# Tokenizer: three-deep ring for the sine features and their bf16 halves, with the high-part matmuls issued ahead of the low-part ones

A Trainium2 kernel in raw Bass, reviewed for correctness before it was run.

## The reference

~~~python
import numpy as np
import jax
import jax.numpy as jnp
def _softmax(x, axis=-1):
    return jax.nn.softmax(x, axis=axis)
def _gelu(x):
    return jax.nn.gelu(x, approximate=True)
def _silu(x):
    return jax.nn.silu(x)
def _sigmoid(x):
    return jax.nn.sigmoid(x)
def _layernorm(x, axis=-1, eps=1e-05):
    m = jnp.mean(x, axis=axis, keepdims=True)
    v = jnp.var(x, axis=axis, keepdims=True)
    return (x - m) / jnp.sqrt(v + eps)
def _scatter_add(tgt, idx, src, axis=0):
    return tgt.at[idx].add(src)
def _segment_sum(src, seg, n):
    return jax.ops.segment_sum(src, seg, n)
kernel_name = 'mk_early_fusion_d1_tok_img768_r4_9acc3d'
def setup_inputs(seed: int=0):
    np.random.seed(seed)
    _w = jnp.asarray
    def _rec_inputs():
        import jax
        import jax.numpy as jnp
        _rk = jax.random.key(seed)
        x = 1.64766e-05 + 1.00005 * jax.random.normal(jax.random.fold_in(_rk, 1), (8, 3, 512, 192), jnp.float32)
        txt = -0.000331106 + 0.408041 * jax.random.normal(jax.random.fold_in(_rk, 2), (8, 128, 192), jnp.float32)
        return (x, txt)
    x, txt = _rec_inputs()
    def _L0_tok_setup():
        import jax, jax.numpy as jnp
        import numpy as np
        NUM_BANDS = 6
        D_MODEL = 192
        B, N = (2, 512)
        IN_FEATURES = 3 * NUM_BANDS * 2 * D_MODEL
        key = jax.random.key(seed)
        k_xyz, k_w = jax.random.split(key)
        xyz = jax.random.normal(k_xyz, (B, 3, N, D_MODEL), dtype=jnp.float32)
        freq_bands = 2.0 ** jnp.linspace(0.0, NUM_BANDS - 1, NUM_BANDS).astype(jnp.float32)
        bound = 1.0 / np.sqrt(IN_FEATURES)
        W = jax.random.uniform(k_w, (D_MODEL, IN_FEATURES), dtype=jnp.float32, minval=-bound, maxval=bound)
        return {'xyz': xyz, 'freq_bands': freq_bands, 'W': W}
    _L0_tok_all = _L0_tok_setup()
    _L0_tok_in = {k: v for k, v in _L0_tok_all.items() if k in ('freq_bands', 'W')}
    del _L0_tok_all
    def _L0_attn_setup():
        import jax, jax.numpy as jnp
        import numpy as np
        DIM, HEADS, DH, G = (192, 12, 64, 4)
        INNER = HEADS * DH
        B, N = (8, 1024)
        LN_EPS = 1e-05
        def _ln(x, g, b):
            m = x.mean(-1, keepdims=True)
            v = ((x - m) ** 2).mean(-1, keepdims=True)
            return (x - m) * jax.lax.rsqrt(v + LN_EPS) * g + b
        def _phi(x):
            return jnp.concatenate([jax.nn.relu(x), jax.nn.relu(-x)], axis=-1)
        key = jax.random.key(seed)
        ks = jax.random.split(key, 12)
        s = 0.02
        return {'x': jax.random.normal(ks[0], (B, N, DIM), jnp.float32), 'Wk': jax.random.normal(ks[1], (DIM, INNER), jnp.float32) * s, 'Wv': jax.random.normal(ks[2], (DIM, INNER), jnp.float32) * s, 'Wq': jax.random.normal(ks[3], (G, DIM, INNER), jnp.float32) * s, 'Wt': jax.random.normal(ks[4], (G, DH, DH), jnp.float32) * s, 'bt': jax.random.normal(ks[5], (G, DH), jnp.float32) * s, 'gt': jnp.ones((G, DH), jnp.float32), 'betat': jnp.zeros((G, DH), jnp.float32), 'Wf': jax.random.normal(ks[6], (G * INNER, INNER), jnp.float32) * s, 'bf': jax.random.normal(ks[7], (INNER,), jnp.float32) * s, 'gf': jnp.ones((INNER,), jnp.float32), 'betaf': jnp.zeros((INNER,), jnp.float32), 'Wo': jax.random.normal(ks[8], (INNER, DIM), jnp.float32) * s, 'bo': jax.random.normal(ks[9], (DIM,), jnp.float32) * s}
    _L0_attn_all = _L0_attn_setup()
    _L0_attn_in = {k: v for k, v in _L0_attn_all.items() if k in ('Wk', 'Wv', 'Wq', 'Wt', 'bt', 'gt', 'betat', 'Wf', 'bf', 'gf', 'betaf', 'Wo', 'bo')}
    del _L0_attn_all
    def _L0_ffn_setup():
        import jax, jax.numpy as jnp
        import numpy as np
        EPS = 1e-06
        def l2_normalize(x, axis):
            norm = jnp.sqrt(jnp.square(x).sum(axis=axis, keepdims=True))
            return x * (1.0 / (norm + EPS))
        key = jax.random.key(seed)
        ks = jax.random.split(key, 8)
        b, m, d = (32, 256, 192)
        n, p = (8, 4)
        h = d // 8
        X = jax.random.normal(ks[0], (b, m, d), dtype=jnp.float32)
        std_slot = float(np.sqrt(2.0 / (d + n * p)))
        slot_params = jax.random.normal(ks[1], (d, n, p), dtype=jnp.float32) * std_slot
        scale = jnp.ones((), dtype=jnp.float32)
        W_down = jax.random.normal(ks[2], (n, d, h), dtype=jnp.float32) * float(np.sqrt(1.0 / d))
        b_down = jnp.zeros((n, h), dtype=jnp.float32)
        W_up = jax.random.normal(ks[3], (n, h, d), dtype=jnp.float32) * float(np.sqrt(1.0 / h))
        b_up = jnp.zeros((n, d), dtype=jnp.float32)
        return {'X': X, 'slot_params': slot_params, 'scale': scale, 'W_down': W_down, 'b_down': b_down, 'W_up': W_up, 'b_up': b_up}
    _L0_ffn_all = _L0_ffn_setup()
    _L0_ffn_in = {k: v for k, v in _L0_ffn_all.items() if k in ('slot_params', 'scale', 'W_down', 'b_down', 'W_up', 'b_up')}
    del _L0_ffn_all
    return {'x': x, 'txt': txt, 'L0_tok_freq_bands': _L0_tok_in['freq_bands'], 'L0_tok_W': _L0_tok_in['W'], 'L0_attn_Wk': _L0_attn_in['Wk'], 'L0_attn_Wv': _L0_attn_in['Wv'], 'L0_attn_Wq': _L0_attn_in['Wq'], 'L0_attn_Wt': _L0_attn_in['Wt'], 'L0_attn_bt': _L0_attn_in['bt'], 'L0_attn_gt': _L0_attn_in['gt'], 'L0_attn_betat': _L0_attn_in['betat'], 'L0_attn_Wf': _L0_attn_in['Wf'], 'L0_attn_bf': _L0_attn_in['bf'], 'L0_attn_gf': _L0_attn_in['gf'], 'L0_attn_betaf': _L0_attn_in['betaf'], 'L0_attn_Wo': _L0_attn_in['Wo'], 'L0_attn_bo': _L0_attn_in['bo'], 'L0_ffn_slot_params': _L0_ffn_in['slot_params'], 'L0_ffn_scale': _L0_ffn_in['scale'], 'L0_ffn_W_down': _L0_ffn_in['W_down'], 'L0_ffn_b_down': _L0_ffn_in['b_down'], 'L0_ffn_W_up': _L0_ffn_in['W_up'], 'L0_ffn_b_up': _L0_ffn_in['b_up']}
def reference(x, txt, L0_tok_freq_bands, L0_tok_W, L0_attn_Wk, L0_attn_Wv, L0_attn_Wq, L0_attn_Wt, L0_attn_bt, L0_attn_gt, L0_attn_betat, L0_attn_Wf, L0_attn_bf, L0_attn_gf, L0_attn_betaf, L0_attn_Wo, L0_attn_bo, L0_ffn_slot_params, L0_ffn_scale, L0_ffn_W_down, L0_ffn_b_down, L0_ffn_W_up, L0_ffn_b_up):
    import jax
    import jax.numpy as jnp
    def _L0_tok_ref(xyz, freq_bands, W):
        import jax, jax.numpy as jnp
        import numpy as np
        NUM_BANDS = 6
        D_MODEL = 192
        B, N = (2, 512)
        IN_FEATURES = 3 * NUM_BANDS * 2 * D_MODEL
        b, c, n, d = xyz.shape
        xb = 2.0 * jnp.pi * xyz[..., None] * freq_bands
        feat = jnp.concatenate([jnp.sin(xb), jnp.cos(xb)], axis=-1)
        feat = feat.reshape(b, n, -1)
        return jnp.einsum('bnf,of->bno', feat, W)
    def _L0_attn_ref(x, Wk, Wv, Wq, Wt, bt, gt, betat, Wf, bf, gf, betaf, Wo, bo):
        import jax, jax.numpy as jnp
        import numpy as np
        DIM, HEADS, DH, G = (192, 12, 64, 4)
        INNER = HEADS * DH
        B, N = (8, 1024)
        LN_EPS = 1e-05
        def _ln(x, g, b):
            m = x.mean(-1, keepdims=True)
            v = ((x - m) ** 2).mean(-1, keepdims=True)
            return (x - m) * jax.lax.rsqrt(v + LN_EPS) * g + b
        def _phi(x):
            return jnp.concatenate([jax.nn.relu(x), jax.nn.relu(-x)], axis=-1)
        b, n, _ = x.shape
        k = (x @ Wk).reshape(b, n, HEADS, DH).transpose(0, 2, 1, 3)
        v = (x @ Wv).reshape(b, n, HEADS, DH).transpose(0, 2, 1, 3)
        q = jnp.einsum('bnd,gde->gbne', x, Wq).reshape(G, b, n, HEADS, DH)
        q = q.transpose(0, 1, 3, 2, 4)
        q = jnp.einsum('gbhnd,gde->gbhne', q, Wt) + bt[:, None, None, None, :]
        q = jax.nn.gelu(q, approximate=False)
        q = _ln(q, gt[:, None, None, None, :], betat[:, None, None, None, :])
        qf = _phi(q) / jnp.sqrt(jnp.float32(2 * DH))
        kf = _phi(k)
        kv = jnp.einsum('bhnd,bhnm->bhdm', kf, v)
        out = jnp.einsum('gbhnd,bhdm->gbhnm', qf, kv)
        ksum = kf.sum(axis=2)
        norm = jnp.einsum('gbhnd,bhd->gbhn', qf, ksum)
        out = out / (norm[..., None] + 1e-06)
        out = out.transpose(1, 3, 0, 2, 4).reshape(b, n, G * INNER)
        fused = jax.nn.gelu(_ln(out @ Wf + bf, gf, betaf), approximate=False)
        return fused @ Wo + bo
    def _L0_ffn_ref(X, slot_params, scale, W_down, b_down, W_up, b_up):
        import jax, jax.numpy as jnp
        import numpy as np
        EPS = 1e-06
        def l2_normalize(x, axis):
            norm = jnp.sqrt(jnp.square(x).sum(axis=axis, keepdims=True))
            return x * (1.0 / (norm + EPS))
        b, m, d = X.shape
        _, n, p = slot_params.shape
        Xn = l2_normalize(X, axis=-1)
        sp = l2_normalize(slot_params, axis=1) * scale
        logits = jnp.einsum('bmd,dnp->bmnp', Xn, sp)
        D = jax.nn.softmax(logits, axis=1)
        C = jax.nn.softmax(logits.reshape(b, m, n * p), axis=2).reshape(b, m, n, p)
        X_tilde = jnp.einsum('bmd,bmnp->bnpd', Xn, D)
        H = jax.nn.gelu(jnp.einsum('bnpd,ndh->bnph', X_tilde, W_down) + b_down[None, :, None, :], approximate=False)
        Y_tilde = jnp.einsum('bnph,nhd->bnpd', H, W_up) + b_up[None, :, None, :]
        Y = jnp.einsum('bnpd,bmnp->bmd', Y_tilde, C)
        return Y
    h = _L0_tok_ref(x, L0_tok_freq_bands, L0_tok_W)
    h = jnp.concatenate([h, txt], axis=1)
    h = h + _L0_attn_ref(_layernorm(h, axis=-1), L0_attn_Wk, L0_attn_Wv, L0_attn_Wq, L0_attn_Wt, L0_attn_bt, L0_attn_gt, L0_attn_betat, L0_attn_Wf, L0_attn_bf, L0_attn_gf, L0_attn_betaf, L0_attn_Wo, L0_attn_bo)
    h = h + _L0_ffn_ref(_layernorm(h, axis=-1), L0_ffn_slot_params, L0_ffn_scale, L0_ffn_W_down, L0_ffn_b_down, L0_ffn_W_up, L0_ffn_b_up)
    return h
_drawn_inputs = setup_inputs
def setup_inputs(seed=0):
    import zlib
    import numpy as np
    out = dict(_drawn_inputs(seed))
    spreads = {'L0_attn_gt': (1.0, 0.553),
     'L0_attn_betat': (0.0, 0.492),
     'L0_attn_gf': (1.0, 0.2),
     'L0_attn_betaf': (0.0, 0.1),
     'L0_ffn_b_down': (0.0, 0.1),
     'L0_ffn_b_up': (0.0, 0.1)}
    factors = {'L0_ffn_slot_params': 4.677, 'L0_ffn_W_down': 3.955}
    for name, (base, spread) in spreads.items():
        noise = np.random.default_rng([zlib.crc32(name.encode()), seed]).standard_normal(out[name].shape)
        drawn = base * np.exp(spread * noise) if base else spread * noise
        out[name] = jnp.asarray(drawn.astype(out[name].dtype))
    for name, factor in factors.items():
        out[name] = (out[name] * factor).astype(out[name].dtype)
    return out
~~~

## The kernel before

This version passed the check below.

Parts that the change does not touch are left out, as marked.

~~~python
from contextlib import ExitStack
import concourse.bass as bass
from concourse import mybir
F32 = mybir.dt.float32
I32 = mybir.dt.int32
BF16 = mybir.dt.bfloat16
ALU = mybir.AluOpType
ACT = mybir.ActivationFunctionType
AX_X = mybir.AxisListType.X
P = 128
BATCH, NIMG, NTXT, DIM = 8, 512, 128, 192
NTOK = NIMG + NTXT
TPB = NTOK // P
TILES = BATCH * TPB
TAIL = DIM - P
BANDS = 6
COORDS = 3 * DIM
FEATS = COORDS * 2 * BANDS
FULL = COORDS // P
SLOTS = 2 * FULL + 1
HALF = 256
ROUND = 1.5 * 2.0 ** 23
SIGN_BIT = -2 ** 31
TWO_PI = 6.283185307179586
HEADS, DH, G = 12, 64, 4
INNER = HEADS * DH
GH = G * HEADS
QCOLS = G * INNER
KVW = DH + 1
LN_EPS = 1e-5
NORM_EPS = 1e-6 * (2 * DH) ** 0.5
EXPERTS, SLOTP, HID = 8, 4, DIM // 8
NP_ = EXPERTS * SLOTP
L2_EPS = 1e-6
def tokenizer(nc, x, txt, bands, tok_w, h, ident):
    with ExitStack() as ctx:
        def sb(name, shape, dt):
            return ctx.enter_context(nc.sbuf_tensor(name, shape, dt))
        def sem(name):
            return ctx.enter_context(nc.semaphore(name))
        w_hi = sb("w_hi", [P, BANDS, SLOTS, DIM], BF16)
        w_lo = sb("w_lo", [P, BANDS, SLOTS, DIM], BF16)
        w_f = sb("w_f", [P, BANDS, SLOTS, DIM], F32)
        fr = sb("fr", [P, BANDS], F32)
        NCH = FULL + 1
        DVE_LO = 1
        xt = sb("xt", [P, 2, NCH, HALF], F32)
        quarter = sb("quarter", [P, 1], F32)
        near = sb("near", [P, NCH, HALF], F32)
        turns = sb("turns", [P, 2, SLOTS, HALF], F32)
        feat = sb("feat", [P, 2, SLOTS, HALF], F32)
        f_hi = sb("f_hi", [P, 2, SLOTS, HALF], BF16)
        f_lo = sb("f_lo", [P, 2, SLOTS, HALF], BF16)
        acc = ctx.enter_context(nc.psum_tensor("acc", [P, 2, 2, 512], F32))
        x_in = [sem(f"x_in{i}") for i in range(2)]
        w_in = [sem(f"w_in{i}") for i in range(BANDS)]
        bands_in, txt_in = sem("bands_in"), sem("txt_in")
        zeroed, ident_ready = sem("zeroed"), sem("ident_ready")
        w_hi_ready, w_lo_ready = sem("w_hi_ready"), sem("w_lo_ready")
        shifted = sem("shifted")
        rounded = sem("rounded")
        reduced = sem("reduced")
        cos_ready = sem("cos_ready")
        hi_ready = sem("f_hi_ready")
        sin_ready = sem("sin_ready")
        quarter_ready = sem("quarter_ready")
        lo_v = sem("lo_v")
        lo_p = sem("lo_p")
        multiplied = sem("multiplied")
        h_ready = sem("h_ready")
        STEPS = 2 * BANDS
        with nc.Block() as block:
            @block.sync
            def _(sp):
                def load(b, u):
                    sp.dma_start(xt[:, u], x[b, u]).then_inc(x_in[u], 16)
                sp.dma_start(fr[:, :], bands.partition_broadcast(P)).then_inc(bands_in, 16)
                load(0, 0)
                for i in range(BANDS):
                    sp.dma_start(w_f[:, i], tok_w[:, i]).then_inc(w_in[i], 16)
                    if i == 0:
                        load(0, 1)
                for b in range(BATCH):
                    sp.dma_start(h[:, TPB * b + TPB - 1, :], txt[b]).then_inc(txt_in, 16)
                with sp.Fori(1, BATCH) as b:
                    for u in range(2):
                        sp.wait_ge(reduced, BANDS * (2 * b + u - 1))
                        load(b, u)
                sp.wait_ge(txt_in, 16 * BATCH)
            @block.tensor
            def _(pe):
                def batch(b):
                    for u in range(2):
                        for i in range(BANDS):
                            s = STEPS * b + BANDS * u + i
                            pe.wait_ge(lo_v, s + 1)
                            pe.wait_ge(lo_p, s + 1)
                            if isinstance(b, int) and u == 0:
                                pe.wait_ge(w_lo_ready, i + 1)
                            if i == 0 and not (isinstance(b, int) and b == 0):
                                pe.wait_ge(h_ready, 2 * b + u - 1)
                            for t in range(2):
                                for k in range(SLOTS):
                                    hi = f_hi[:, i % 2, k, t * P:(t + 1) * P]
                                    lo = f_lo[:, i % 2, k, t * P:(t + 1) * P]
                                    out = acc[:, u, t, 0:DIM]
                                    first, end = i == 0 and k == 0, i == BANDS - 1 and k == SLOTS - 1
                                    nc.tensor.matmul(out, hi, w_hi[:, i, k, :], start=first, stop=False)
                                    nc.tensor.matmul(out, hi, w_lo[:, i, k, :], start=False, stop=False)
                                    last = nc.tensor.matmul(out, lo, w_hi[:, i, k, :], start=False, stop=end)
                            last.then_inc(multiplied, 1)
                batch(0)
                with pe.Fori(1, BATCH) as b:
                    batch(b)
            @block.scalar
            def _(act):
                def store_h(b, u):
                    act.wait_ge(multiplied, STEPS * b + BANDS * (u + 1))
                    nc.scalar.activation(h[:, bass.ds(TPB * b + 2 * u, 2), :], acc[:, u, :, 0:DIM],
                                         ACT.Copy).then_inc(h_ready, 1)
                def batch(b, first_batch):
                    for u in range(2):
                        for i in range(BANDS):
                            if first_batch and u == 0:
                                act.wait_ge(w_in[i], 16)
                                nc.scalar.activation(w_hi[:, i], w_f[:, i], ACT.Copy).then_inc(w_hi_ready, 1)
                            s = STEPS * b + BANDS * u + i
                            early = first_batch and u == 0 and i < 2
                            act.wait_ge(cos_ready, s + 1)
                            if not early:
                                act.wait_ge(multiplied, s - 1)
                            nc.scalar.activation(f_hi[:, i % 2, 0:FULL], turns[:, i % 2, 0:FULL], ACT.Sin,
                                                 scale=TWO_PI)
                            nc.scalar.activation(f_hi[:, i % 2, FULL:SLOTS], turns[:, i % 2, FULL:SLOTS], ACT.Sin,
                                                 bias=quarter[:, 0:1], scale=TWO_PI).then_inc(hi_ready, 1)
                            if not early:
                                act.wait_ge(lo_v, s - 1)
                                act.wait_ge(lo_p, s - 1)
                            nc.scalar.activation(feat[:, i % 2, 0:FULL], turns[:, i % 2, 0:FULL], ACT.Sin,
                                                 scale=TWO_PI)
                            nc.scalar.activation(feat[:, i % 2, FULL:SLOTS], turns[:, i % 2, FULL:SLOTS], ACT.Sin,
                                                 bias=quarter[:, 0:1], scale=TWO_PI).then_inc(sin_ready, 1)
                            if i == 2 and not (first_batch and u == 0):
                                store_h(b + u - 1, 1 - u)
                act.wait_ge(quarter_ready, 1)
                batch(0, True)
                with act.Fori(1, BATCH) as b:
                    batch(b, False)
                store_h(BATCH - 1, 1)
            @block.vector
            def _(dve):
                def reduce(b, u, i, first):
                    s = STEPS * b + BANDS * u + i
                    f = fr[:, i:i + 1]
                    if i == 0:
                        dve.wait_ge(x_in[u], 16 * b + 16)
                    if not (first and s == 0):
                        dve.wait_ge(reduced, s)
                    nc.vector.tensor_scalar(near[:, :, :], xt[:, u], f, ROUND, ALU.mult, ALU.add).then_inc(shifted, 1)
                    dve.wait_ge(shifted, s + 1)
                    nc.vector.tensor_scalar(near[:, :, :], near[:, :, :], ROUND, None, ALU.subtract).then_inc(rounded, 1)
                    dve.wait_ge(rounded, s + 1)
                    if not (first and s < 2):
                        dve.wait_ge(sin_ready, s - 1)
                    nc.vector.scalar_tensor_tensor(
                        out=turns[:, i % 2, 0:NCH, :].rearrange("p c n -> p (c n)"),
                        in0=xt[:, u].rearrange("p c n -> p (c n)"), scalar=f,
                        in1=near[:, :, :].rearrange("p c n -> p (c n)"),
                        op0=ALU.mult, op1=ALU.subtract).then_inc(reduced, 1)
                    dve.wait_ge(reduced, s + 1)
                    bits = turns[:, i % 2].bitcast(I32)
                    nc.vector.tensor_scalar(bits[:, NCH:SLOTS, :], bits[:, 0:FULL, :], SIGN_BIT, None, ALU.bitwise_or)
                    nc.vector.tensor_scalar(bits[P - TAIL:P, FULL, :], bits[P - TAIL:P, FULL, :], SIGN_BIT, None,
                                            ALU.bitwise_or)
                    nc.vector.tensor_scalar(turns[0:P - TAIL, i % 2, FULL, :], turns[0:P - TAIL, i % 2, FULL, :],
                                            0.25, None, ALU.subtract).then_inc(cos_ready, 1)
                def split(b, u, i, first):
                    s = STEPS * b + BANDS * u + i
                    dve.wait_ge(sin_ready, s + 1)
                    dve.wait_ge(hi_ready, s + 1)
                    if not (first and s < 2):
                        dve.wait_ge(multiplied, s - 1)
                    nc.vector.tensor_tensor(f_lo[:, i % 2, 0:DVE_LO, :], feat[:, i % 2, 0:DVE_LO, :],
                                            f_hi[:, i % 2, 0:DVE_LO, :], ALU.subtract).then_inc(lo_v, 1)
                def batch(b, first, last_batch):
                    for u in range(2):
                        for i in range(BANDS):
                            if i < BANDS - 1:
                                reduce(b, u, i + 1, first)
                            elif u == 0:
                                reduce(b, 1, 0, first)
                            elif not last_batch:
                                reduce(b + 1, 0, 0, False)
                            split(b, u, i, first)
                dve.wait_ge(bands_in, 16)
                nc.vector.memset(quarter[:, :], TWO_PI / 4).then_inc(quarter_ready, 1)
                reduce(0, 0, 0, True)
                batch(0, True, False)
                with dve.Fori(1, BATCH - 1) as b:
                    batch(b, False, False)
                batch(BATCH - 1, False, True)
            @block.gpsimd
            def _(pool):
                nc.gpsimd.memset(ident[:, :], 0.0).then_inc(zeroed, 1)
                pool.wait_ge(zeroed, 1)
                nc.gpsimd.affine_select(out=ident[:, :], in_=ident[:, :], compare_op=ALU.not_equal, fill=1.0,
                                        base=0, pattern=[[-1, P]], channel_multiplier=1).then_inc(ident_ready, 1)
                def batch(b, first):
                    for u in range(2):
                        for i in range(BANDS):
                            if first and u == 0:
                                pool.wait_ge(w_hi_ready, i + 1)
                                nc.gpsimd.tensor_tensor(w_lo[:, i], w_f[:, i], w_hi[:, i],
                                                        ALU.subtract).then_inc(w_lo_ready, 1)
                            s = STEPS * b + BANDS * u + i
                            pool.wait_ge(sin_ready, s + 1)
                            pool.wait_ge(hi_ready, s + 1)
                            if not (first and s < 2):
                                pool.wait_ge(multiplied, s - 1)
                            nc.gpsimd.tensor_tensor(f_lo[:, i % 2, DVE_LO:SLOTS, :], feat[:, i % 2, DVE_LO:SLOTS, :],
                                                    f_hi[:, i % 2, DVE_LO:SLOTS, :], ALU.subtract).then_inc(lo_p, 1)
                batch(0, True)
                with pool.Fori(1, BATCH) as b:
                    batch(b, False)
def attention_weights(nc, a, w, stats, h, ident):
    with ExitStack() as ctx:
        def sb(name, shape, dt):
            return ctx.enter_context(nc.sbuf_tensor(name, shape, dt))
        def sem(name):
            return ctx.enter_context(nc.semaphore(name))
        kv_f = sb("kv_f", [P, 2, 2 * INNER], F32)
        wq_t = sb("wq_t", [P, G * HEADS // 2, 2 * P], F32)
        wt = sb("wt_diag", [P, G, P], F32)
        bn = sb("bn", [P, 2, 6], F32)
        bias = wq_t[:, 0:QCOLS // (2 * P), :].rearrange("p n c -> p (n c)")
        wo_f = wq_t[:, QCOLS // (2 * P):, :].rearrange("p n c -> p (n c)")[:, 0:INNER // P * DIM].rearrange(
            "p (c d) -> p c d", d=DIM)
        ps_f = ctx.enter_context(nc.psum_tensor("ps_f", [P, 4, 512], F32))
        kv_in, wq_in, wt_in, bias_in, wo_in, small_in = (sem(n) for n in (
            "kv_in", "wq_in", "wt_in", "bias_in", "wo_in", "small_in"))
        halved, folded, fold_hi, fold_lo = sem("halved"), sem("folded"), sem("fold_hi"), sem("fold_lo")
        kv_hi_done, kv_lo_done, wo_hi_done, wo_lo_done = (sem(n) for n in (
            "kv_hi_done", "kv_lo_done", "wo_hi_done", "wo_lo_done"))
        bias_hi, bias_lo, signs_done = sem("bias_hi"), sem("bias_lo"), sem("signs_done")
        bn_done, mean_done, var_done, rstd_done = sem("bn_done"), sem("mean_done"), sem("var_done"), sem("rstd_done")
        eps_set = sem("eps_set")
        LOW = 96
        PAIRS = G * HEADS // 2
        with nc.Block() as block:
# ... lines 250 to 277 left out
            def _(pool):
                nc.gpsimd.memset(w['half'][:, :], -0.5).then_inc(halved, 1)
                nc.gpsimd.memset(w['eps'][:, :], LN_EPS).then_inc(eps_set, 1)
                pool.wait_ge(kv_hi_done, 1)
                nc.gpsimd.tensor_tensor(w['kv_lo'], kv_f[:, :, :], w['kv_hi'], ALU.subtract).then_inc(kv_lo_done, 1)
                pool.wait_ge(mean_done, TILES)
                nc.gpsimd.tensor_scalar(stats[:, :, 1], stats[:, :, 1], 1.0, LN_EPS, ALU.mult, ALU.add).then_inc(var_done, 1)
# ... lines 285 to 300 left out
            def _(dve):
# ... lines 302 to 307 left out
                for u in range(PAIRS):
                    dve.wait_ge(fold_hi, u + 1)
                    cols = slice(u * P, (u + 1) * P)
                    src = ps_f[:, u % 4, 0:2 * P].rearrange("p (n c) -> p n c", n=2)
                    nc.vector.tensor_tensor(w['q_lo'][:, 0, cols], src[:, 0], w['q_hi'][:, 0, cols], ALU.subtract)
                    nc.vector.tensor_tensor(w['q_lo'][0:TAIL, 1, cols], src[0:TAIL, 1], w['q_hi'][0:TAIL, 1, cols],
                                            ALU.subtract).then_inc(fold_lo, 1)
                    for n in range(2 * u, min(2 * u + 2, TILES)):
                        row_stats(n)
                dve.wait_ge(bias_hi, 1)
                nc.vector.tensor_tensor(w['q_lo'][LOW:LOW + 1, 1, :], bias[LOW:LOW + 1, :],
                                        w['q_lo'][LOW:LOW + 1, 1, :], ALU.subtract).then_inc(bias_lo, 1)
                dve.wait_ge(wo_hi_done, 1)
                nc.vector.tensor_tensor(w['wo_lo'][:, :, :], wo_f, w['wo_hi'][:, :, :], ALU.subtract).then_inc(wo_lo_done, 1)
                dve.wait_ge(small_in, 16 * 6)
                for n in ('gt', 'betat'):
                    nc.vector.tensor_scalar(w[n][DH:P, :], w[n][DH:P, :], -1.0, None, ALU.mult).then_inc(signs_done, 1)
def keys_and_values(nc, a, w, kv_hi, kv_lo, stats, h, ident):
    HH = HEADS // 2
    HC = HH * DH
    WF_CHUNKS = QCOLS // P
    PER_BATCH = WF_CHUNKS // BATCH
    with ExitStack() as ctx:
        def sb(name, shape, dt):
            return ctx.enter_context(nc.sbuf_tensor(name, shape, dt))
        def sem(name):
            return ctx.enter_context(nc.semaphore(name))
# ... lines 335 to 343 left out
        ps_x = ctx.enter_context(nc.psum_tensor("ps_x2", [P, 512], F32))
        ps_p = ctx.enter_context(nc.psum_tensor("ps_p", [P, 2, 2, 512], F32))
        ps_kv = ctx.enter_context(nc.psum_tensor("ps_kv", [P, 2, 512], F32))
# ... lines 347 to 354 left out
        with nc.Block() as block:
# ... lines 356 to 366 left out
            def _(pe):
                def turn_x(n):
# ... lines 369 to 374 left out
                    last.then_inc(x_turned, 1)
                def project(n, hf, early):
                    if hf == 0:
                        pe.wait_ge(xh_ready, n + 1)
                        pe.wait_ge(xl_ready, n + 1)
                    if not early:
                        pe.wait_ge(kf_ready, 2 * n + hf - 1)
                        pe.wait_ge(v_lo_ready, 2 * n + hf - 1)
# ... lines 383 to 390 left out
                    last.then_inc(projected, 1)
                def accumulate(b, n, t, hf, first_batch):
                    for s in (kf_hi_ready, kf_lo_ready, v_hi_ready, v_lo_ready):
                        pe.wait_ge(s, 2 * n + hf + 1)
                    if t == 0 and not first_batch:
                        pe.wait_ge(kv_lo_ready, 2 * b - 1 + hf)
                    for j in range(HH):
# ... lines 398 to 405 left out
                    last.then_inc(summed, 1)
                def tile(b, t, first_batch, last_batch):
                    n = TPB * b + t
                    first = first_batch and t == 0
                    project(n, 0, first)
                    if not first:
                        accumulate(b, n - 1, (t - 1) % TPB, 1, first_batch)
                    project(n, 1, first)
                    if not (last_batch and t == TPB - 1):
                        turn_x(n + 1)
                    accumulate(b, n, t, 0, first_batch)
                turn_x(0)
                for t in range(TPB):
# ... lines 419 to 426 left out
            def _(act):
                def move_x(n):
# ... lines 429 to 432 left out
                    nc.scalar.activation(xh[:, :, :], ps_x[:, 0:2 * P].rearrange("p (k n) -> p k n", k=2),
                                         ACT.Copy).then_inc(xh_ready, 1)
                def key_features(n, hf, early):
                    act.wait_ge(projected, 2 * n + hf + 1)
                    if not early:
                        act.wait_ge(kf_hi_ready, 2 * n + hf - 1)
                        act.wait_ge(kf_lo_ready, 2 * n + hf - 1)
                    src = ps_p[:, hf, 0, 0:HC].rearrange("p (h d) -> p h d", h=HH)
                    nc.scalar.activation(kf[:, hf, :, 0, :], src, ACT.Relu)
                    nc.scalar.activation(kf[:, hf, :, 1, :], src, ACT.Relu, scale=-1.0).then_inc(kf_ready, 1)
                    if not early:
                        act.wait_ge(summed, 2 * n + hf - 1)
                    nc.scalar.activation(v_hi[:, hf, :, 0:DH], ps_p[:, hf, 1, 0:HC].rearrange("p (h d) -> p h d", h=HH),
                                         ACT.Copy).then_inc(v_hi_ready, 1)
                def store_kv(b, hf):
                    act.wait_ge(summed, 2 * TPB * b + 2 * (TPB - 1) + hf + 1)
                    nc.scalar.activation(kv_hi[:, b, hf * HH:(hf + 1) * HH, :],
                                         ps_kv[:, hf, 0:HH * KVW].rearrange("p (h d) -> p h d", h=HH),
                                         ACT.Copy).then_inc(kv_hi_ready, 1)
                def batch(b, first, last):
                    for t in range(TPB):
                        n = TPB * b + t
                        early = first and t == 0
                        key_features(n, 0, early)
                        if t == 0 and not first:
                            store_kv(b - 1, 0)
                            store_kv(b - 1, 1)
                        if not (last and t == TPB - 1):
                            move_x(n + 1)
                        key_features(n, 1, early)
                        if t < PER_BATCH:
                            act.wait_ge(wf_in[t], 16 * b + 16)
# ... lines 465 to 475 left out
            def _(dve):
                def normalize(n):
                    if not is0(n):
                        dve.wait_ge(x_turned, n)
                    nc.vector.tensor_scalar(xn[:, 0:DIM], h[:, n, :], stats[:, n, 0:1], stats[:, n, 1:2],
                                            ALU.subtract, ALU.mult)
                    nc.vector.tensor_scalar(xn[:, DIM:2 * P], h[:, n, P:DIM], stats[:, n, 0:1], stats[:, n, 1:2],
                                            ALU.subtract, ALU.mult).then_inc(x_norm, 1)
                def low_x(n):
                    dve.wait_ge(xh_ready, n + 1)
                    nc.vector.tensor_tensor(xl[:, :], ps_x[:, 0:P], xh[:, 0, :], ALU.subtract)
                    nc.vector.tensor_tensor(xh[TAIL:P, 1, :], ps_x[TAIL:P, P:2 * P], xh[TAIL:P, 1, :],
                                            ALU.subtract).then_inc(xl_ready, 1)
                def halves(n, hf, early):
                    dve.wait_ge(kf_ready, 2 * n + hf + 1)
                    if not early:
                        dve.wait_ge(summed, 2 * n + hf - 1)
                    nc.vector.tensor_copy(kf_hi[:, hf], kf[:, hf]).then_inc(kf_hi_ready, 1)
                    dve.wait_ge(v_hi_ready, 2 * n + hf + 1)
                    nc.vector.tensor_tensor(v_lo[:, hf, :, 0:DH], ps_p[:, hf, 1, 0:HC].rearrange("p (h d) -> p h d", h=HH),
                                            v_hi[:, hf, :, 0:DH], ALU.subtract).then_inc(v_lo_ready, 1)
                def store_kv(b, hf):
                    dve.wait_ge(kv_hi_ready, 2 * b + hf + 1)
                    nc.vector.tensor_tensor(kv_lo[:, b, hf * HH:(hf + 1) * HH, :],
                                            ps_kv[:, hf, 0:HH * KVW].rearrange("p (h d) -> p h d", h=HH),
                                            kv_hi[:, b, hf * HH:(hf + 1) * HH, :], ALU.subtract).then_inc(kv_lo_ready, 1)
                def batch(b, first, last):
                    for t in range(TPB):
                        n = TPB * b + t
                        early = first and t == 0
                        if not (last and t == TPB - 1):
                            normalize(n + 1)
                        halves(n, 0, early)
                        if t == 0 and not first:
                            store_kv(b - 1, 0)
                            store_kv(b - 1, 1)
                        if not (last and t == TPB - 1):
                            low_x(n + 1)
                        halves(n, 1, early)
                for t_, v in ((v_hi, 1.0), (v_lo, 0.0)):
                    for hf in range(2):
# ... lines 517 to 526 left out
            def _(pool):
                def batch(b, first):
                    for t in range(TPB):
                        n = TPB * b + t
                        for hf in range(2):
                            pool.wait_ge(kf_hi_ready, 2 * n + hf + 1)
                            if not (first and t == 0):
                                pool.wait_ge(summed, 2 * n + hf - 1)
                            nc.gpsimd.tensor_tensor(kf_lo[:, hf], kf[:, hf], kf_hi[:, hf],
                                                    ALU.subtract).then_inc(kf_lo_ready, 1)
                        if t < PER_BATCH:
                            c = PER_BATCH * b + t
                            pool.wait_ge(wf_hi_ready, c + 1)
                            nc.gpsimd.tensor_tensor(w['wf_lo'][:, c, :], wf_f[:, t, :], w['wf_hi'][:, c, :],
                                                    ALU.subtract).then_inc(wf_lo_ready, 1)
                batch(0, True)
                with pool.Fori(1, BATCH) as b:
                    batch(b, False)
def attend(nc, w, shared, kv_hi, kv_lo, stats, h, ident):
    OCT, QUAD = 8, 4
    NO, NQ = GH // OCT, GH // QUAD
    OC, QC = OCT * DH, QUAD * DH
    FC = INNER // P
    HC = INNER // 2
    RING = 3
    with ExitStack() as ctx:
        def sb(name, shape, dt):
            return ctx.enter_context(nc.sbuf_tensor(name, shape, dt))
        def sem(name):
            return ctx.enter_context(nc.semaphore(name))
        flat = shared[:, :, :].rearrange("p a b -> p (a b)")
        q = flat[:, 0:RING * OC].rearrange("p (r h d) -> p r h d", r=RING, h=OCT)
        y = flat[:, RING * OC:RING * OC + INNER]
        ys = flat[:, RING * OC + INNER:RING * OC + 2 * INNER]
        xn = sb("xn3", [P, 2 * P], F32)
        xh = sb("xh3", [P, 2, P], BF16)
# ... lines 563 to 580 left out
        ps_a = ctx.enter_context(nc.psum_tensor("ps_a", [P, 2, 512], F32))
        ps_t = ctx.enter_context(nc.psum_tensor("ps_t3", [P, 2, 512], F32))
        ps_o = ctx.enter_context(nc.psum_tensor("ps_o", [P, 512], F32))
        ps_u = ctx.enter_context(nc.psum_tensor("ps_u", [P, 512], F32))
        ps_y = ctx.enter_context(nc.psum_tensor("ps_y", [P, 2, 512], F32))
# ... lines 586 to 591 left out
        USES = ("oct3", "oct4", "oct5", "x", "oct0", "oct1", "f0", "f1", "oct2", "r")
# ... lines 593 to 654 left out
        with nc.Block() as block:
# ... lines 656 to 767 left out
            def _(act):
                def gelu(tile, j):
                    act.wait_ge(s["queries"], count(tile, j, NO))
                    if (n := earlier(tile, j, NO, RING)) is not None:
                        act.wait_ge(s["q_scaled"], n)
                    nc.scalar.activation(q[:, j % RING].rearrange("p h d -> p (h d)"), ps_a[:, bank[f"oct{j}"], 0:OC],
                                         ACT.Gelu).then_inc(s["gelu_done"], 1)
                def square(tile, j):
                    act.wait_ge(s["centered"], count(tile, j, NO))
                    if (n := earlier(tile, j, NO, 2)) is not None:
                        act.wait_ge(s["q_ssq_s"], n)
                    nc.scalar.activation(sq[:, j % 2], q[:, j % RING], ACT.Square, scale=DH ** -0.5).then_inc(s["squared"], 1)
                def features(tile, k):
                    act.wait_ge(s["q_turned"], count(tile, k, NQ))
# ... lines 782 to 831 left out
            def _(dve):
                def normalize_x(tile):
                    if (n := earlier(tile, 0, 1, 1)) is not None:
                        dve.wait_ge(s["x_turned"], n)
                    t = tile.t
                    for lo, a_, b_ in ((0, 0, DIM), (DIM, P, DIM)):
                        last = nc.vector.tensor_scalar(xn[:, lo:lo + b_ - a_], h[:, t, a_:b_], stats[:, t, 0:1],
                                                       stats[:, t, 1:2], ALU.subtract, ALU.mult)
                    last.then_inc(s["x_norm"], 1)
                def low_x(tile):
                    dve.wait_ge(s["xe_ready"], count(tile, 0, 1))
                    if (n := earlier(tile, 0, 1, 1)) is not None:
                        dve.wait_ge(s["queries"], NO * n)
                    nc.vector.tensor_tensor(xl[:, :], ps_a[:, bank["x"], 0:P], xh[:, 0, :], ALU.subtract)
                    nc.vector.tensor_tensor(xh[TAIL:P, 1, :], ps_a[TAIL:P, bank["x"], P:2 * P], xh[TAIL:P, 1, :],
                                            ALU.subtract).then_inc(s["xl_ready"], 1)
                def sum_q(tile, j):
                    dve.wait_ge(s["gelu_done"], count(tile, j, NO))
                    if (n := earlier(tile, j, NO, 2)) is not None:
                        dve.wait_ge(s["centered"], n)
                    nc.vector.tensor_reduce(mean[:, j % 2], q[:, j % RING], AX_X, ALU.add).then_inc(s["q_sum"], 1)
                    dve.wait_ge(s["q_sum"], count(tile, j, NO))
                    nc.vector.tensor_scalar(mean[:, j % 2], mean[:, j % 2], 1.0 / DH, None,
                                            ALU.mult).then_inc(s["q_mean_s"], 1)
                def center(tile, j):
                    dve.wait_ge(s["q_mean_s"], count(tile, j, NO))
                    nc.vector.tensor_tensor(q[:, j % RING], q[:, j % RING],
                                            mean[:, j % 2].unsqueeze(2).broadcast_to([P, OCT, DH]),
                                            ALU.subtract).then_inc(s["centered"], 1)
                def sum_squares(tile, j):
                    dve.wait_ge(s["squared"], count(tile, j, NO))
# ... lines 863 to 865 left out
                def scale_q(tile, j):
                    dve.wait_ge(s["q_rstd"], count(tile, j, NO))
                    if (n := earlier(tile, j, NO, 2)) is not None:
                        dve.wait_ge(s["q_turned"], 2 * n)
                    nc.vector.tensor_tensor(z[:, j % 2, :, 0, :], q[:, j % RING],
                                            ssq[:, j % 2].unsqueeze(2).broadcast_to([P, OCT, DH]),
                                            ALU.mult).then_inc(s["q_scaled"], 1)
# ... lines 873 to 895 left out
                def low_outputs(tile, k):
# ... lines 897 to 899 left out
                    nc.vector.tensor_tensor(o_lo[:, k % 2], ps_u[:, 0:QC], o_hi[:, k % 2],
                                            ALU.subtract).then_inc(s["o_lo_done"], 1)
                def move_y(tile):
                    dve.wait_ge(s["fused"], count(tile, NQ - 1, NQ))
# ... lines 904 to 915 left out
                def normalize_y(tile):
                    dve.wait_ge(s["y_rstd"], count(tile, 0, 1))
                    nc.vector.tensor_scalar(y, y, yst[:, 0:1], yst[:, 1:2], ALU.subtract, ALU.mult).then_inc(s["y_norm"], 1)
                def high_ys(tile):
                    dve.wait_ge(s["ys_done"], count(tile, 1, 2))
# ... lines 921 to 971 left out
            def _(pool):
# ... lines 973 to 979 left out
                def low_phi(tile, k):
# ... lines 981 to 983 left out
                    nc.gpsimd.tensor_tensor(phi_lo[:, k % 2], phi[:, k % 2], phi_hi[:, k % 2],
                                            ALU.subtract).then_inc(s["phi_lo_done"], 1)
                def rstd_y(tile):
                    pool.wait_ge(s["y_aggr"], count(tile, 0, 1))
# ... lines 988 to 990 left out
                def low_ys(tile):
                    pool.wait_ge(s["ys_hi_done"], count(tile, 0, 1))
                    if (n := earlier(tile, 0, 1, 1)) is not None:
                        pool.wait_ge(s["out_proj"], n)
                    nc.gpsimd.tensor_tensor(ys_lo[:, :], ys, ys_hi[:, :], ALU.subtract).then_inc(s["ys_lo_done"], 1)
                def slot(tile, k):
                    if k % 2 == 1:
# ... lines 998 to 1011 left out
def soft_experts(nc, a, out, h, ident):
    with ExitStack() as ctx:
        def sb(name, shape, dt=F32):
            return ctx.enter_context(nc.sbuf_tensor(name, shape, dt))
        def sem(name):
            return ctx.enter_context(nc.semaphore("ff_" + name))
# ... lines 1018 to 1052 left out
        with ExitStack() as one:
            ps_x = one.enter_context(nc.psum_tensor("ps_x4", [P, 2, 512], F32))
            ps_l = one.enter_context(nc.psum_tensor("ps_l4", [P, 2, 512], F32))
            ps_c = one.enter_context(nc.psum_tensor("ps_c4", [P, 512], F32))
            ps_d = one.enter_context(nc.psum_tensor("ps_d4", [P, 512], F32))
            ps_ct = one.enter_context(nc.psum_tensor("ps_ct4", [P, 2, 512], F32))
            HT = NTOK // 2
# ... lines 1060 to 1065 left out
            with nc.Block() as block:
# ... lines 1067 to 1097 left out
                def _(dve):
# ... lines 1099 to 1157 left out
                    def combine(b, u, again):
# ... lines 1159 to 1164 left out
                        nc.vector.tensor_tensor(cl[:, u], lg, cmax[:, u].unsqueeze(2).broadcast_to([P, TPB, NP_]),
                                                ALU.subtract).then_inc(s["cshift"], 1)
                    def combine_scale(b, u, again):
                        dve.wait_ge(s["cexp"], b + 1)
# ... lines 1169 to 1286 left out
        with ExitStack() as two:
            ps_h = two.enter_context(nc.psum_tensor("ps_h4", [P, 512], F32))
            ps_y = two.enter_context(nc.psum_tensor("ps_y4", [P, 2, 512], F32))
            ps_r = two.enter_context(nc.psum_tensor("ps_r4", [P, 2, 512], F32))
            ps_o = two.enter_context(nc.psum_tensor("ps_o4", [P, 3, 512], F32))
            down, hid, up, biased, yturned, yr_ready, mixed, added, out_done = (
                sem(n) for n in ("down", "hid", "up", "biased", "yturned", "yr_ready", "mixed", "added", "out_done"))
            BQ = BATCH * SLOTP
            GROUPS = [(0, 2), (2, 2), (4, 1)]
# ... lines 1296 to 1358 left out
def early_fusion_kernel(nc, a, out):
    with ExitStack() as ctx:
        def sb(name, shape, dt):
            return ctx.enter_context(nc.sbuf_tensor(name, shape, dt))
# ... lines 1363 to 1365 left out
        with ExitStack() as attn:
            def sa(name, shape, dt):
                return attn.enter_context(nc.sbuf_tensor(name, shape, dt))
# ... lines 1369 to 1384 left out
_OUTS = [((8, 640, 192), 'float32')]
# ... lines 1386 to 1420 left out
def kernel(**inputs):
# ... lines 1422 to 1427 left out
    for name, a in _layout(inputs).items():
        arrays[f"in_{name}_dram"] = _np.ascontiguousarray(a)
        args[name] = nc.dram_tensor(f"in_{name}_dram", a.shape, _mybir.dt.from_np(a.dtype), kind="ExternalInput").ap()
    shape, dtype = _OUTS[0]
    out = nc.dram_tensor("out_0_dram", shape, _mybir.dt.from_np(_np.dtype(dtype)), kind="ExternalOutput").ap()
# ... lines 1433 to 1436 left out
~~~

## The change

The tokenizer multiplies sine and cosine features, split into a bf16 high half and a bf16 low half, by weights split the same way. The change lets TensorE start on the two products that need only the high half as soon as ScalarE has written it, and wait for the low half only before the third product. To give the engines more room, `feat`, `f_hi` and `f_lo` go from two slots to a ring of three, and the reuse waits move back by one step. `turns`, `near` and `xt` keep their depth.

~~~diff
--- before.py
+++ after.py
@@ -42,16 +42,17 @@
         w_lo = sb("w_lo", [P, BANDS, SLOTS, DIM], BF16)
         w_f = sb("w_f", [P, BANDS, SLOTS, DIM], F32)
         fr = sb("fr", [P, BANDS], F32)
         NCH = FULL + 1
+        RING = 3
         DVE_LO = 1
         xt = sb("xt", [P, 2, NCH, HALF], F32)
         quarter = sb("quarter", [P, 1], F32)
         near = sb("near", [P, NCH, HALF], F32)
         turns = sb("turns", [P, 2, SLOTS, HALF], F32)
-        feat = sb("feat", [P, 2, SLOTS, HALF], F32)
-        f_hi = sb("f_hi", [P, 2, SLOTS, HALF], BF16)
-        f_lo = sb("f_lo", [P, 2, SLOTS, HALF], BF16)
+        feat = sb("feat", [P, RING, SLOTS, HALF], F32)
+        f_hi = sb("f_hi", [P, RING, SLOTS, HALF], BF16)
+        f_lo = sb("f_lo", [P, RING, SLOTS, HALF], BF16)
         acc = ctx.enter_context(nc.psum_tensor("acc", [P, 2, 2, 512], F32))
         x_in = [sem(f"x_in{i}") for i in range(2)]
         w_in = [sem(f"w_in{i}") for i in range(BANDS)]
         bands_in, txt_in = sem("bands_in"), sem("txt_in")
@@ -92,23 +93,26 @@
                 def batch(b):
                     for u in range(2):
                         for i in range(BANDS):
                             s = STEPS * b + BANDS * u + i
-                            pe.wait_ge(lo_v, s + 1)
-                            pe.wait_ge(lo_p, s + 1)
+                            pe.wait_ge(hi_ready, s + 1)
                             if isinstance(b, int) and u == 0:
                                 pe.wait_ge(w_lo_ready, i + 1)
                             if i == 0 and not (isinstance(b, int) and b == 0):
                                 pe.wait_ge(h_ready, 2 * b + u - 1)
                             for t in range(2):
                                 for k in range(SLOTS):
-                                    hi = f_hi[:, i % 2, k, t * P:(t + 1) * P]
-                                    lo = f_lo[:, i % 2, k, t * P:(t + 1) * P]
-                                    out = acc[:, u, t, 0:DIM]
-                                    first, end = i == 0 and k == 0, i == BANDS - 1 and k == SLOTS - 1
-                                    nc.tensor.matmul(out, hi, w_hi[:, i, k, :], start=first, stop=False)
-                                    nc.tensor.matmul(out, hi, w_lo[:, i, k, :], start=False, stop=False)
-                                    last = nc.tensor.matmul(out, lo, w_hi[:, i, k, :], start=False, stop=end)
+                                    hi = f_hi[:, i % RING, k, t * P:(t + 1) * P]
+                                    nc.tensor.matmul(acc[:, u, t, 0:DIM], hi, w_hi[:, i, k, :],
+                                                     start=i == 0 and k == 0, stop=False)
+                                    nc.tensor.matmul(acc[:, u, t, 0:DIM], hi, w_lo[:, i, k, :], start=False, stop=False)
+                            pe.wait_ge(lo_v, s + 1)
+                            pe.wait_ge(lo_p, s + 1)
+                            for t in range(2):
+                                for k in range(SLOTS):
+                                    lo = f_lo[:, i % RING, k, t * P:(t + 1) * P]
+                                    last = nc.tensor.matmul(acc[:, u, t, 0:DIM], lo, w_hi[:, i, k, :], start=False,
+                                                            stop=i == BANDS - 1 and k == SLOTS - 1)
                             last.then_inc(multiplied, 1)
                 batch(0)
                 with pe.Fori(1, BATCH) as b:
                     batch(b)
@@ -124,22 +128,22 @@
                             if first_batch and u == 0:
                                 act.wait_ge(w_in[i], 16)
                                 nc.scalar.activation(w_hi[:, i], w_f[:, i], ACT.Copy).then_inc(w_hi_ready, 1)
                             s = STEPS * b + BANDS * u + i
-                            early = first_batch and u == 0 and i < 2
+                            early = first_batch and u == 0 and i < RING
                             act.wait_ge(cos_ready, s + 1)
                             if not early:
-                                act.wait_ge(multiplied, s - 1)
-                            nc.scalar.activation(f_hi[:, i % 2, 0:FULL], turns[:, i % 2, 0:FULL], ACT.Sin,
+                                act.wait_ge(multiplied, s + 1 - RING)
+                            nc.scalar.activation(f_hi[:, i % RING, 0:FULL], turns[:, i % 2, 0:FULL], ACT.Sin,
                                                  scale=TWO_PI)
-                            nc.scalar.activation(f_hi[:, i % 2, FULL:SLOTS], turns[:, i % 2, FULL:SLOTS], ACT.Sin,
+                            nc.scalar.activation(f_hi[:, i % RING, FULL:SLOTS], turns[:, i % 2, FULL:SLOTS], ACT.Sin,
                                                  bias=quarter[:, 0:1], scale=TWO_PI).then_inc(hi_ready, 1)
                             if not early:
-                                act.wait_ge(lo_v, s - 1)
-                                act.wait_ge(lo_p, s - 1)
-                            nc.scalar.activation(feat[:, i % 2, 0:FULL], turns[:, i % 2, 0:FULL], ACT.Sin,
+                                act.wait_ge(lo_v, s + 1 - RING)
+                                act.wait_ge(lo_p, s + 1 - RING)
+                            nc.scalar.activation(feat[:, i % RING, 0:FULL], turns[:, i % 2, 0:FULL], ACT.Sin,
                                                  scale=TWO_PI)
-                            nc.scalar.activation(feat[:, i % 2, FULL:SLOTS], turns[:, i % 2, FULL:SLOTS], ACT.Sin,
+                            nc.scalar.activation(feat[:, i % RING, FULL:SLOTS], turns[:, i % 2, FULL:SLOTS], ACT.Sin,
                                                  bias=quarter[:, 0:1], scale=TWO_PI).then_inc(sin_ready, 1)
                             if i == 2 and not (first_batch and u == 0):
                                 store_h(b + u - 1, 1 - u)
                 act.wait_ge(quarter_ready, 1)
@@ -177,12 +181,12 @@
                 def split(b, u, i, first):
                     s = STEPS * b + BANDS * u + i
                     dve.wait_ge(sin_ready, s + 1)
                     dve.wait_ge(hi_ready, s + 1)
-                    if not (first and s < 2):
-                        dve.wait_ge(multiplied, s - 1)
-                    nc.vector.tensor_tensor(f_lo[:, i % 2, 0:DVE_LO, :], feat[:, i % 2, 0:DVE_LO, :],
-                                            f_hi[:, i % 2, 0:DVE_LO, :], ALU.subtract).then_inc(lo_v, 1)
+                    if not (first and s < RING):
+                        dve.wait_ge(multiplied, s + 1 - RING)
+                    nc.vector.tensor_tensor(f_lo[:, i % RING, 0:DVE_LO, :], feat[:, i % RING, 0:DVE_LO, :],
+                                            f_hi[:, i % RING, 0:DVE_LO, :], ALU.subtract).then_inc(lo_v, 1)
                 def batch(b, first, last_batch):
                     for u in range(2):
                         for i in range(BANDS):
                             if i < BANDS - 1:
@@ -214,12 +218,12 @@
                                                         ALU.subtract).then_inc(w_lo_ready, 1)
                             s = STEPS * b + BANDS * u + i
                             pool.wait_ge(sin_ready, s + 1)
                             pool.wait_ge(hi_ready, s + 1)
-                            if not (first and s < 2):
-                                pool.wait_ge(multiplied, s - 1)
-                            nc.gpsimd.tensor_tensor(f_lo[:, i % 2, DVE_LO:SLOTS, :], feat[:, i % 2, DVE_LO:SLOTS, :],
-                                                    f_hi[:, i % 2, DVE_LO:SLOTS, :], ALU.subtract).then_inc(lo_p, 1)
+                            if not (first and s < RING):
+                                pool.wait_ge(multiplied, s + 1 - RING)
+                            nc.gpsimd.tensor_tensor(f_lo[:, i % RING, DVE_LO:SLOTS, :], feat[:, i % RING, DVE_LO:SLOTS, :],
+                                                    f_hi[:, i % RING, DVE_LO:SLOTS, :], ALU.subtract).then_inc(lo_p, 1)
                 batch(0, True)
                 with pool.Fori(1, BATCH) as b:
                     batch(b, False)
 def attention_weights(nc, a, w, stats, h, ident):
~~~

## The check

The check is the build for the chip, then a run in the instruction-level simulator with its race detector on. The run must end, and the outputs must be finite and agree with the reference within bounds. The ways it can end:

A. it passes
B. a data race: two accesses to the same memory (SBUF, PSUM or DRAM) that nothing orders, a PSUM bank conflict among them
C. a semaphore race: a wait that different increments can meet, or an increment or clear that is not ordered with a wait and can change what the wait sees
D. deadlock or hang: instructions wait on each other for ever, whether the build finds the cycle, the simulator stops, or the run times out
E. NaN or inf turns up in an output or on the way
F. wrong values: finite, but they differ from the reference by more than the check allows
G. a read of memory that was never written or still holds another tile's data, or an access out of bounds
H. the build refuses the kernel: no space, an operand or instruction that the hardware rules do not allow, or a check of the builder such as low-precision accumulation
I. the chip stops the program with an error

## The review, before the run

Let s = 12b + 6u + i, running 0..95. Both 12 and 6 are multiples of 3, so `i % RING` equals s mod 3 across the u and batch boundaries. The parity of `i % 2` for `turns` also holds. A counter reads s+1 once step s is done.

**`f_hi`.** ScalarE writes it; TensorE, VectorE and GpSimd read it. TensorE now waits directly on `pe.wait_ge(hi_ready, s + 1)`, which the second of the two Sin activations increments. Before rewriting a slot, ScalarE waits for `multiplied` >= s+1-3 = s-2, so matmul step s-3 is done. That step's low matmuls waited for `lo_v` and `lo_p` >= s-2, so both splits that read the old `f_hi` are also finished. Skipping the wait for `i < RING` in the first half covers s = 0, 1, 2, each a first use of its slot.

**`feat`.** ScalarE rewrites a slot after `lo_v` and `lo_p` >= s-2, so both splits of step s-3 are done. The splits wait for `sin_ready` >= s+1 before reading. Safe.

**`f_lo`.** VectorE writes slot 0 of nine and GpSimd writes 1..8, which are disjoint. Each waits for `multiplied` >= s-2 before rewriting. TensorE waits for both counters before the low loop. Safe.

**`turns`.** It still has two slots. `reduce` waits for `sin_ready` >= s-1, which is step s-2, the last user of that slot. All four Sin reads still use `i % 2`, matching the writer.

**Weights.** In the first half TensorE waits for `w_lo_ready` >= i+1. GpSimd had waited for `w_hi_ready` before that, so `w_hi` and `w_lo` are both covered. Later halves only reread them.

**PSUM.** `acc[:, u, t]` is one 2 KiB bank per (u, t), four banks in all. `start` is set only on the first high matmul of each bank at i = 0, k = 0. The Trainium skill's PSUM page says that such a matmul clears the written bits of its own bank only, so opening t = 1 leaves t = 0 alone. All low matmuls use `start=False` on columns already written. `stop` falls on the last low matmul of each bank. Reuse waits for `h_ready` >= 2b+u-1, which is the store of (b-1, u). `multiplied` is incremented on the final low matmul, after both banks are done.

**Deadlock.** ScalarE at s needs matmul step s-3. That step needs splits s-3, and VectorE reaches them after `reduce(s-2)`, which needs `sin_ready` >= s-3. Seen from ScalarE at s, each of these dependencies points to an earlier step. `store_h` at i = 2 needs the previous half's six steps, whose features ScalarE has already produced. TensorE at (b, 1, 0) needs the store made at ScalarE step (b, 0, 2), also earlier. In the first half, step 0 needs `w_lo_ready` = 1, which GpSimd issues before its first split.

**Counts.** `hi_ready`, `sin_ready`, `lo_v`, `lo_p` and `multiplied` each gain one per step from one engine, ending at 96. Loop trips start at s = 12, so no wait value is negative.

**Space.** This deserves the least trust. Bytes per partition:
- The three weight tensors take 20736 + 20736 + 41472 = 82944.
- `xt`, `near` and `turns` take 10240 + 5120 + 18432.
- `feat` takes 27648, and `f_hi` and `f_lo` 13824 each.
- `fr` and `quarter` take 28.

The tokenizer totals 172060. With `h` at 30720 and an fp32 `ident` at 512 the sum is 203292. The Trainium skill's SBUF page gives about 208 KiB usable, or 212992, so roughly 9.7 kB remain. The outer allocations are in omitted lines, but `stats`, the `w` tensors and the attention buffers appear to belong to the later `attn` stack.

**Numerics.** The same three products are summed in fp32 in a different order, a rounding-level difference. Ring slot 2 is written at s = 2 before any read.

Chances: A 92%, B 2%, C 1%, D 1%, E 0.5%, F 1%, G 0.5%, H 1.5%, I 0.5%.

Forecast: A

## The result

The version passed the check.

## Which parts matter

Each of these was run through the same check:

- the change without its part at lines 104 to 110 (from `hi = f_hi[:, i % 2, k, t * P:(t + 1) * P]`) of the kernel before: read memory that it had not written, or went out of bounds ("RuntimeError: Attempt to read data for sbuf tensor f_lo (id: 18) accessed memory that's uninitialized")
- the change without its part at lines 128 to 141 (from `early = first_batch and u == 0 and i < 2`) of the kernel before: read memory that it had not written, or went out of bounds ("RuntimeError: Attempt to read data for sbuf tensor feat (id: 16) accessed memory that's uninitialized")
- the change without its part at lines 181 to 221 (from `if not (first and s < 2):`) of the kernel before: failed with a data race ("RaceCondition: Single-core race (core 0) / READ(feat) without proper synchronization with prior op WRITE(feat) which is Activation instruction #19, but this READ is only synchronized with Activation instructions through #15. / Prior Instruction I-1544 : ACT Activation wait:S[lo_p]>=1 out=[dt.float32@feat_set:[[6912, 128], [1, 1024]]] in=[dt.float32@turns_set+2304:[[4608, 128], [1, 1024]], 0, 6.283185307179586, 0] func=ActivationFunctionType.Sin ")

## Why

The change holds because every user of the three rings picks the same slot and each reuse wait is exactly as deep as the ring. Take s = 12b + 6u + i. Both 12 and 6 are multiples of 3, so `i % RING` equals s mod 3 across the half and batch boundaries too.

**TensorE against the low halves.** The old loop waited for `lo_v` and `lo_p` before any matmul, which also covered `f_hi`, since both splits wait for `hi_ready`. The new loop waits for `pe.wait_ge(hi_ready, s + 1)` first. It takes the two low waits only before the loop that reads `f_lo`.

The run without the new matmul part shows why the second pair of waits is needed. The early `hi_ready` wait was in place, but nothing ordered the `f_lo` read, and the simulator reported "sbuf tensor f_lo (id: 18) accessed memory that's uninitialized".

**ScalarE as producer.** It writes `f_hi[:, i % RING, ...]` and `feat[:, i % RING, ...]` while still reading `turns[:, i % 2, ...]`. Without this part it writes only slots 0 and 1. The splits then read slot 2 at s = 2, which nothing has written. The run ended in an uninitialised read of `feat`, consistent with that.

**VectorE and GpSimd as readers of `feat`.** Before rewriting a slot, ScalarE waits for `lo_v` and `lo_p` to reach `s + 1 - RING`, so both splits of step s-3 are done. That is enough only if those splits were the slot's last readers.

In the run without the split part, the splits used `i % 2`. The printed write has `wait:S[lo_p]>=1`, starts at offset 0 of `feat`, and reads `turns` at offset 2304, which is its slot 1. That fits s = 3 only.

Counting from one, ScalarE issues five activations per step in the first half: one `w_hi` copy and four Sins. So #19 is the first `feat` write of s = 3 and #15 is the last Sin of s = 2. A split at s = 2 with `i % 2` reads slot 0 after `sin_ready` reaches 3, while step s = 3 is free to overwrite it. The detector's message fits that pair: it names the write as #19 and a read synchronised only through #15.

**`f_lo` and `f_hi` reuse.** Both splits and ScalarE wait for `multiplied` to reach `s + 1 - RING`. TensorE increments it on the last low matmul of a step, after all reads of that step's `f_hi` and `f_lo`. The same value shows that the splits which read the old `f_hi` are finished.

**PSUM.** In each batch, only the first high matmul into each `acc[:, u, t]` has `start` set. The low matmuls come later with `start=False`, so they add onto columns already written.

**Progress.** ScalarE at step s waits for matmul step s-3. That needs split s-3, which VectorE reaches after `reduce(s-2)`. That reduce needs `sin_ready` >= s-3, posted by ScalarE at step s-4, earlier in its code.

**What is not settled.** No run shows the reuse depth alone. If ScalarE's wait on `multiplied` were one count looser, `s - RING`, it could overwrite an `f_hi` slot that TensorE may still be reading for step s-3 (not run). The other reuse waits follow from that one: matmul step s-3 waited for both splits, and the splits at s wait for ScalarE's step s. Loosening one of them alone would therefore not show as an early overwrite (not run). A ring of four with `i % RING` would fail to line up at the half boundary, because 6 is not a multiple of 4 (not run). Whether the change saves time is not shown.

## On a chip

The pass leaves open whether the longer run-ahead gains any time, since no timing is shown. It also leaves open how close the chip's Sin comes to the simulator's: the Trainium skill's ScalarE page describes Sin as a table of cubics with an error budget, while the agreement checked here is the simulator's.

## The review in hindsight

The forecast was right. The deciding step was the first one: showing that `i % RING` equals s mod 3 because 12 and 6 are multiples of 3, then checking each reuse wait as step s-3. The three runs with a part left out break just the things the review had closed: the low waits before the low loop, the producer's slot index, and the readers' slot index against `lo_v` and `lo_p`.

The review gave its least trust to space. The build accepted the kernel, so the allocations fit. That agrees with its sum of about 203 kB against 212992 bytes but does not confirm the figure, since the outer allocations are in lines left out. Its note that `turns` keeps `i % 2` on both sides was also needed, since the same activations mix two ring depths.

No real flaw shows. It could have added that a depth not dividing 6 would break the index.

## What to carry to other kernels

When a ring is deepened, check that every producer and every reader moved to the new slot index together; here, leaving out either side gave an uninitialised read or a race. When a consumer is split so that part of it starts earlier, check that the dropped wait reappears before the part that still needs it, and that whatever it implied in passing is now waited for directly. Then check that the reuse wait matches the depth and that the index stays in step across loop boundaries.
